# A change to a kernel

A Trainium2 kernel in raw Bass. Each change is traced through the code before it is run; then its result is given, and at the end why.

## The inputs

The reference program's inputs, by name, type and shape:

~~~text
x: float32 [6250, 128]
src: int32 [200000]
dst: int32 [200000]
edge_attr_3: float32 [200000, 3]
edge_type_50: int32 [200000]
edge_weight: float32 [200000]
L0_gnn_bases: float32 [4, 128, 128]
L0_gnn_comps: float32 [50, 4]
L0_gnn_alpha: float32 [50, 1]
L1_gnn_W_up0: float32 [32, 32]
L1_gnn_W_up1: float32 [32, 32]
L1_gnn_mlp_w0: float32 [8, 64]
L1_gnn_mlp_b0: float32 [64]
L1_gnn_mlp_w1: float32 [64, 64]
L1_gnn_mlp_b1: float32 [64]
L1_gnn_mlp_w2: float32 [64, 128]
L1_gnn_mlp_b2: float32 [128]
L1_gnn_W_out0: float32 [64, 32]
L1_gnn_W_out1: float32 [64, 32]
~~~

## The kernel

This version passes the check below. Parts that the changes do not touch are left out, as marked.

~~~python
import numpy as np
import concourse.bass as bass
import concourse.mybir as mybir
from contextlib import ExitStack
F32, BF16, I32 = mybir.dt.float32, mybir.dt.bfloat16, mybir.dt.int32
ALU = mybir.AluOpType
ACT = mybir.ActivationFunctionType
AXX = mybir.AxisListType.X
P = 128
D = 128
NODES = 6250
NT = -(-NODES // P) + 1
NPAD = NT * P
EDGES = 200000
TPS = 4
# ... lines 16 to 32 stand in the diff
MUL = 32
GSLOT = 4
GSLOT0 = 2
CHUNK = 16
NCH = TILES // CHUNK
EPS = 1e-5
DB = 5
SQ3 = 3.0 ** 0.5
def build(nc, a, out):
    ctx = ExitStack()
    with ctx:
        def sb(name, shape, dt=F32):
            return ctx.enter_context(nc.sbuf_tensor(name, shape, dt))
        def ps(name, shape, dt=F32):
            return ctx.enter_context(nc.psum_tensor(name, shape, dt))
        def sem(name):
            return ctx.enter_context(nc.semaphore(name))
        def dram(name, shape):
# ... lines 51 to 57 stand in the diff
        arena = sb("arena", [P, 12800])
        emb = arena
        rows_i = arena[:, 0:BLOCKS * 5 * P].bitcast(I32)
        src_rows = rows_i[:, 0:BLOCKS * P].rearrange("q (j e) -> q j e", j=BLOCKS)
        dst_rows = rows_i[:, BLOCKS * P:2 * BLOCKS * P].rearrange("q (j e) -> q j e", j=BLOCKS)
# ... lines 63 to 69 stand in the diff
        M0 = 2 * TPS * 2 * D
        hid0 = coef_mem[:, M0:M0 + 256]
# ... lines 72 to 84 left out
        wedge = gmem[:, 1024:2048].rearrange("p (s i x) -> p s i x", s=2, i=TPS)
        wsum = gmem[:, 2048:3072].rearrange("p (s x) -> p s x", s=2)
# ... lines 87 to 95 stand in the diff
        fold_in = arena[:, 0:2 * DB * 2 * D].rearrange("p (b t x) -> p b t x", b=2, t=DB)
        ulen, utmp = coef_mem[:, 0:COLS], coef_mem[:, COLS:2 * COLS]
        same = sb("same", [P, 2, TPS, P])
        zero = sb("zero", [P, 800])
        ident = sb("ident", [P, P])
        iota = sb("iota", [P, P])
# ... lines 102 to 110 stand in the diff
        flags = sb("flags", [1, 2], I32)
        st_edge = sb("st_edge", [P, RING, TPS, 6])
        gidx = sb("gidx", [P, RING, TPS], I32)
        sidx = sb("sidx", [P, TPS, TPS], I32)
# ... lines 115 to 125 left out
        ones = sb("ones", [P, P])
# ... lines 127 to 133 left out
        dinv = sb("dinv", [P, NT])
# ... lines 135 to 139 left out
        bank = [ps(f"bank{i}", [P, 512]) for i in range(8)]
# ... lines 141 to 143 left out
        zeroed = sem("zeroed")
# ... lines 145 to 149 left out
        hots, chunk_mm = sem("hots"), sem("chunk_mm")
        deg_mm, deg_row, deg_t = sem("deg_mm"), sem("deg_row"), sem("deg_t")
        vec_done, root_done = sem("vec_done"), sem("root_done")
        scale_done = sem("scale_done")
        wprep = sem("wprep")
        based, based_mm = sem("based"), sem("based_mm")
        ext_ok, ext_mm, viol_ok, viol_mm = sem("ext_ok"), sem("ext_mm"), sem("viol_ok"), sem("viol_mm")
        flag_ok = sem("flag_ok")
        typ_hots, coef_mm, coef_out = sem("typ_hots"), sem("coef_chunk_mm"), sem("coef_out")
        h_done, h_turned, hT_out, node_mm, node_ev = (sem(k) for k in ("h_done", "h_turned", "hT_out", "node_mm", "node_ev"))
# ... lines 160 to 168 stand in the diff
        pool_done = [sem("pool_done0"), sem("pool_done1")]
        st_out = sem("st_out")
        COUNTS = {
# ... lines 172 to 174 left out
            "f1": {"dve": "staged near_ok mids_ok", "pe": "h0_mm h1_mm w_mm summed", "act": "h0_ok h1_ok sum_ok", "pool": "let_go"},
            "g1": {"dve": "staged same_ok tmp_ok sidx_ok mids_ok", "pe": "spread ranked h0_mm h1_mm w_mm summed",
# ... lines 177 to 188 stand in the diff
                    eng.sem_inc(K[k][n], LEAD)
            for s in MORE[who]:
# ... lines 191 to 194 left out
        def steps(j, n):
            return j * RING + (n + LEAD)
        def hold(eng):
            eng.wait_ge(padded, 1)
# ... lines 199 to 209 left out
        def _(sp):
# ... lines 211 to 260 left out
            with sp.If(flag == 0):
# ... lines 262 to 264 left out
                    sp.wait_ge(F["summed"], steps(j, q - TPS + 1))
                    sp.dma_start(win[:, q % TPS, :], rows[bass.ds(node * NB, P), :]).then_inc(win_in[q % TPS], 16)
                def one_pass(j, loads):
                    for q in range(RING):
                        window(j, q)
                        if q % 4 == 3 and q // 4 < len(loads):
                            b = q // 4
                            sp.wait_ge(F["hot_ok"], steps(j, q + 1))
                            types(b, *loads[b])
                with sp.Fori(0, PASSES - 2) as j:
# ... lines 275 to 282 stand in the diff
                        sp.wait_ge(typ_hots, c * 2 + (b - 1 + LEAD))
                        types(b, c * (2 * TYPES) + b * TYPES)
                sp.wait_ge(typ_hots, NCH - 3 + LEAD)
# ... lines 286 to 310 stand in the diff
                sp.wait_ge(K["g1"]["w_mm"], STEPS + 1 + LEAD)
            sp.sem_inc(layer_done[1], 1)
            for k in range(NT // DB):
                if k >= 2:
                    sp.wait_ge(fold_c, (k - 1) * DB + LEAD)
                sp.dma_start(fold_in[:, k % 2, :, :], acc1[k * DB * P:(k + 1) * DB * P, :].rearrange("(t p) d -> p t d", p=P)).then_inc(ld_fold[k % 2], 16)
# ... lines 317 to 323 left out
        def _(pool):
            start(pool, "pool")
            IX = bass.IndirectOffsetOnAxis
            def gather(k, tab, gat, slots, j, s):
                pool.wait_ge(K[k]["staged"], steps(j, s + 1))
                pool.sem_inc(K[k]["let_go"], 1)
                for i in range(TPS):
                    pool.indirect_dma_start(gat[:, s % slots, i, :], None, tab, IX(ap=gidx[:, s % RING, i:i + 1], axis=0)).then_inc(got[k][s % slots], 16)
            def add_step(k, j, q):
                S = K[k]
# ... lines 334 to 345 stand in the diff
                        r = (NT - 1) * P + n * (P // LEAD)
                        pool.dma_start(acc[r:r + P // LEAD, 0:D], zero[0:P // LEAD, 0:D]).then_inc(s, 16)
# ... lines 348 to 352 left out
            with pool.Else():
                G = K["g0"]
# ... lines 355 to 362 left out
                        pool.wait_ge(G["summed"], steps(j, q))
# ... lines 364 to 370 left out
            with pool.If(flag == 0):
                F = K["f1"]
                prime("f1", [acc1])
                for s in range(GSLOT - 1):
                    gather("f1", xtab, gat1, GSLOT, 0, s)
                with pool.Fori(0, PASSES) as j:
# ... lines 377 to 388 stand in the diff
            with pool.Else():
                G = K["g1"]
# ... lines 391 to 393 left out
                with pool.Fori(0, PASSES) as j:
                    for q in range(RING):
                        pool.wait_ge(G["summed"], steps(j, q))
                        gather("g1", xtab, gat1, GSLOT, j, q + GSLOT - 1)
                        pool.wait_ge(G["sidx_ok"], steps(j, q + 1))
                        pool.wait_ge(G["sum_ok"], steps(j, q + 1))
                        for i in range(TPS):
                            pool.wait_ge(added["g1"][0], j * (16 * RING * TPS) + 16 * (q * TPS + i + LEAD))
                            pool.sem_inc(G["let_go"], 1)
                            pool.indirect_dma_start(acc1, IX(ap=sidx[:, q % TPS, i:i + 1], axis=0), sum_out[:, q % 2, i, :], None,
                                                    compute_op=ALU.add).then_inc(added["g1"][0], 16)
                        pool.wait_ge(added["g1"][0], j * (16 * RING * TPS) + 16 * ((q + 1) * TPS + LEAD))
                        pool.sem_inc(G["out_free"], 1)
# ... lines 407 to 410 left out
        def _(act):
            start(act, "act")
            C = nc.scalar.copy
# ... lines 414 to 426 left out
            def node_rows(base, w):
                def norm(n, b):
                    hold(act)
                    act.wait_ge(h_turned, n + (base - 1 + LEAD))
                    nc.scalar.activation(hrow[:, b, :], xn[:, bass.ds(n, 1), :].rearrange("p o d -> p (o d)"), ACT.Relu,
                                         bias=nbias[:, bass.ds(n, 1)], scale=rstd[:, bass.ds(n, 1)]).then_inc(h_done, 1)
# ... lines 433 to 454 left out
            with act.If(flag == 0):
                F = K["f0"]
                with act.Fori(0, PASSES) as j:
                    for q in range(RING):
                        act.wait_ge(F["m_mm"], steps(j, q + 1))
# ... lines 460 to 466 stand in the diff
                    for b in range(2):
                        hold(act)
                        act.wait_ge(coef_mm, c * 2 + (b + 1 + LEAD))
                        C(coef_mem[:, bass.ds(c * (2 * CHUNK * NB) + b * CHUNK * NB, CHUNK * NB)], bank[b][:, 0:CHUNK * NB]).then_inc(coef_out, 1)
                act.wait_ge(coef_out, NCH + LEAD)
                G = K["g0"]
                with act.Fori(0, PASSES) as j:
                    for q in range(RING):
                        hold(act)
                        act.wait_ge(got["g0"][q % GSLOT0], j * (16 * TPS * RING // GSLOT0) + 16 * TPS * (q // GSLOT0 + 1))
                        for i in range(TPS):
                            for b in range(NB):
                                g = gat0[:, q % GSLOT0, i, b * D:(b + 1) * D]
# ... lines 480 to 497 stand in the diff
                act.wait_ge(S["h1_mm"], steps(j, n))
# ... lines 499 to 519 stand in the diff
                        for h in range(2):
                            last = C(sum_out[:, q % 2, 2 * h:2 * h + 2, :], bank[h][:, :].rearrange("p (i x) -> p i x", i=2))
                        last.then_inc(G["sum_ok"], 1)
            with act.Fori(0, NT // 2) as t:
                for b in range(2):
                    act.wait_ge(fold_t, t * 2 + (b + 1 + LEAD))
# ... lines 526 to 528 left out
        def _(dve):
            start(dve, "dve")
            own = [0]
            def link(ins):
                own[0] += 1
                ins.then_inc(dve_own, 1)
                dve.wait_ge(dve_own, own[0])
# ... lines 536 to 545 left out
            V.memset(w_o[:, :, :], 0.0)
# ... lines 547 to 552 stand in the diff
            ids = BLOCKS * P
            dve.wait_ge(ld_src, 48)
            V.tensor_copy(arena[:, 0:ids], rows_i[:, 0:ids]).then_inc(rows_ok, 1)
            dve.wait_ge(ld_dst, 48)
            V.tensor_copy(arena[:, ids:2 * ids], rows_i[:, ids:2 * ids]).then_inc(rows_ok, 1)
# ... lines 558 to 591 left out
            V.tensor_scalar(dinv[:, :], bank[3][:, 0:NT], 1.0, None, ALU.max).then_inc(vec_done, 1)
# ... lines 593 to 595 left out
            link(V.tensor_tensor(dinv[:, :], dinv[:, :], dpos[:, :], ALU.mult))
            link(V.tensor_tensor(rstd[:, :], rstd[:, :], dinv[:, :], ALU.mult))
# ... lines 598 to 629 stand in the diff
            link(V.tensor_scalar(table[:, :], table[:, :], alpha[:, 0:1], None, ALU.mult))
# ... lines 631 to 659 left out
            def same_rows(k, j, q):
                S, L = K[k], int(k[1])
# ... lines 662 to 664 left out
            def scatter_rows(k, j, q):
                S, L = K[k], int(k[1])
                dve.wait_ge(S["sidx_ok"], steps(j, q))
                dve.wait_ge(S["ranked"], steps(j, q + 1))
                V.tensor_scalar(dupd[:, :], bank[3][:, TPS * (q % 2):TPS * (q % 2) + TPS], pcol[:, 2:3], pcol[:, 3:4], ALU.is_gt, ALU.mult).then_inc(S["tmp_ok"], 1)
                dve.wait_ge(S["tmp_ok"], steps(j, q + 1))
                V.tensor_tensor(sidx[:, q % TPS, :], dupd[:, :], st_edge[:, q % RING, :, L], ALU.max).then_inc(S["sidx_ok"], 1)
            def stage0(k, j, s, rows):
                c0 = j * (RING * TPS) + s * TPS
                last = V.tensor_copy(st_edge[:, s % RING, :, 0:2], edge[:, bass.ds(c0, TPS), 0:2])
                if rows:
                    last = V.tensor_copy(gidx[:, s % RING, :], edge[:, bass.ds(c0, TPS), 1])
# ... lines 677 to 689 stand in the diff
                m = mid[:, q % 2, :, :]
                mc = m[:, :, 2 * MUL:].rearrange("p i (c k) -> p i c k", c=3)
                unit = st_edge[:, q % RING, :, 2:5].unsqueeze(3).to_broadcast([P, TPS, 3, MUL])
                done = j * RING + (q + 1)
                dve.wait_ge(got[k][q % GSLOT], j * (16 * TPS * RING // GSLOT) + 16 * TPS * (q // GSLOT + 1))
                V.tensor_tensor(vdot[:, :, :, :], gv, unit, ALU.mult).then_inc(own[0], 1)
# ... lines 696 to 707 left out
            with dve.If(flag == 0):
                F = K["f0"]
                def hot(j, s):
# ... lines 711 to 713 left out
                    dve.wait_ge(F["coef_mm"], steps(j, s - 1))
# ... lines 715 to 721 stand in the diff
                    cf = bank[6 + s % 2][:, 0:TPS * NB].rearrange("p (i b) -> p i b", b=NB)
                    V.tensor_tensor(wedge[:, s % 2, :, :].rearrange("p i (n b) -> p i n b", b=NB),
                                    near[:, s % 2, :, :].unsqueeze(3).to_broadcast([P, TPS, WIN, NB]),
                                    cf.unsqueeze(2).to_broadcast([P, TPS, WIN, NB]), ALU.mult).then_inc(F["le_ok"], 1)
# ... lines 726 to 732 left out
                scatter_rows("f0", 0, 0)
                with dve.Fori(0, PASSES) as j:
                    for q in range(RING):
                        hold(dve)
                        dve.wait_ge(F["summed"], steps(j, q))
                        stage0("f0", j, q + 3, False)
                        hot(j, q + 2)
# ... lines 740 to 746 stand in the diff
                with dve.Fori(0, NCH // 2) as c:
                    for b in range(2):
                        dve.wait_ge(ld_typ[b], c * 16 + 16)
                        dve.wait_ge(coef_mm, c * 2 + (b - 1 + LEAD))
                        V.tensor_scalar(typ_hot[:, b, :], typ[:, b, :], pcol[0:64, 0:1], None, ALU.is_equal).then_inc(typ_hots, 1)
                dve.wait_ge(coef_mm, NCH + LEAD)
# ... lines 753 to 756 left out
                with dve.Fori(0, PASSES) as j:
                    for q in range(RING):
                        hold(dve)
# ... lines 760 to 789 stand in the diff
            link(V.tensor_tensor(gap, gap, gap, ALU.mult))
# ... lines 791 to 806 stand in the diff
                    dve.wait_ge(F["staged"], steps(j, s + 1))
                    V.tensor_tensor(near1[:, s % 2, :, :], iota[:, 0:WIN].unsqueeze(1).to_broadcast([P, TPS, WIN]),
                                    st_edge[:, s % RING, :, 5:6].to_broadcast([P, TPS, WIN]), ALU.is_equal).then_inc(F["near_ok"], 1)
                for s in range(GSLOT):
                    stage1("f1", 0, s)
                near_rows1(0, 0)
# ... lines 813 to 827 stand in the diff
                G = K["g1"]
                for s in range(GSLOT):
                    stage1("g1", 0, s)
                same_rows("g1", 0, 0)
# ... lines 832 to 837 stand in the diff
                        same_rows("g1", j, q + 1)
                        mids("g1", j, q)
                        dve.wait_ge(G["out_free"], steps(j, q - 2))
# ... lines 841 to 848 left out
        def _(pe):
            start(pe, "pe")
            T = nc.tensor
# ... lines 852 to 870 left out
            with pe.Fori(0, NCH // 2) as c:
                for b in range(2):
                    pe.wait_ge(hots, c * 2 + (b + 1 + LEAD))
                    for i in range(CHUNK):
                        last = T.matmul(bank[2][0:NT, 0:P], hi_hot[:, b, i, :], lo_hot[:, b, i, :], start=False, stop=False)
                    last.then_inc(chunk_mm, 1)
# ... lines 877 to 888 stand in the diff
                    pe.wait_ge(hT_out, n + (base - 1 + LEAD))
                    T.transpose(bank[6 + b][:, 0:P], hrow[:, b, :], ident[:, :]).then_inc(h_turned, 1)
                def prod(n, b):
                    pe.wait_ge(hT_out, n + (base + 1 + LEAD))
                    pe.wait_ge(node_ev, n + (base - 1 + LEAD))
# ... lines 894 to 901 left out
                    prod(NT - 2 + b, b)
# ... lines 903 to 911 stand in the diff
                S, L = K[k], int(k[1])
                pe.wait_ge(S["staged"], steps(j, q + 1))
                pe.wait_ge(S["same_ok"], steps(j, q))
# ... lines 915 to 917 left out
            def rank(k, j, q):
                S = K[k]
# ... lines 920 to 927 left out
                    pe.wait_ge(F["hot_ok"], steps(j, q + 1))
# ... lines 929 to 949 left out
                        pe.wait_ge(F["sum_ok"], steps(j, q - 1))
# ... lines 951 to 953 left out
            with pe.Else():
                G = K["g0"]
# ... lines 956 to 965 left out
                with pe.Fori(0, PASSES) as j:
                    for q in range(RING):
# ... lines 968 to 970 left out
                        pe.wait_ge(G["sum_ok"], steps(j, q - 1))
                        for i in range(TPS):
                            for b in range(NB):
                                last = T.matmul(bank[q % 2][:, i * D:(i + 1) * D], same[:, q % 2, i, :], gat0[:, q % GSLOT0, i, b * D:(b + 1) * D],
                                                start=(b == 0), stop=(b == NB - 1))
# ... lines 976 to 984 stand in the diff
                T.matmul(bank[6][:, 256:512], w_m1[:, :], hid0, start=True, stop=True).then_inc(S["h1_mm"], 1)
            def mlp_out(k, j, q):
                S = K[k]
                pe.wait_ge(S["mids_ok"], steps(j, q - 1))
# ... lines 989 to 993 left out
                last.then_inc(S["w_mm"], 1)
            with pe.If(flag == 0):
                F = K["f1"]
                mlp("f1", 0, 0)
# ... lines 998 to 1013 stand in the diff
                G = K["g1"]
                spread("g1", 0, 0)
# ... lines 1016 to 1025 left out
                        pe.wait_ge(G["sum_ok"], steps(j, q))
# ... lines 1027 to 1056 left out
def constants():
    p = np.arange(P)
    pcol = np.zeros((P, 8), np.float32)
    pcol[:, 0] = p
    pcol[:, 1] = 2.0 ** (63 - p)
    pcol[:, 2] = 2.5 * 2.0 ** (63 - p)
# ... lines 1063 to 1069 stand in the diff
    from concourse.bass_utils import run_bass_kernel_spmd
    nc = bacc.Bacc("TRN2", target_bir_lowering=False, num_devices=1)
# ... lines 1072 to 1077 left out
~~~

## The check

Each version is built for the chip and then run in the instruction-level simulator with its race detector on. The run must end, and the outputs must be finite and agree with the reference within bounds. A version can fail by a data race, a semaphore race, a deadlock, NaN or inf, wrong values, a read of memory that it has not written, or a refusal by the build. The simulator fills memory that was never written with NaN and refuses most reads of bytes that still belong to an earlier tile.

## Change 1, to the kernel above

~~~diff
--- before.py
+++ after.py
@@ -16,17 +16,18 @@
 RING = 8
 GROUPS = 16
 TILES = 1568
-TPG = TILES // GROUPS
 PASSES = TILES // (TPS * RING)
 STEPS = TILES // TPS
 BLOCKS = 13
 COLS = BLOCKS * P
 WIN = P // 4
 LEAD = 4
-EPG = TPG * P
+QUARTER = STEPS // 4
+STEP_EDGES = TPS * P
+ACCS = 2 * TPS
+EARLY = 8
 PAD_NODE = NODES
 NB = 4
-EMB_PARTS = [(n * 3200, (n + 1) * 3200) for n in range(4)]
 NREL = 50
 CENTERS = 8
 HID = 64
@@ -51,7 +52,7 @@
             return nc.dram_tensor(name, shape, F32, kind="Internal").ap()
         ytab = dram("ytab", [NPAD, NB * D])
         xtab = dram("xtab", [NPAD, D])
-        acc0 = [dram(f"acc0_{i}", [NPAD, D]) for i in range(TPS)]
+        acc0 = [dram(f"acc0_{i}", [NPAD, D]) for i in range(ACCS)]
         acc1 = dram("acc1", [NPAD, 2 * D])
         xn = sb("xn", [P, NT, D])
         edge = sb("edge", [P, COLS, 6])
@@ -63,7 +64,7 @@
         attr_rows = arena[:, 2 * BLOCKS * P:5 * BLOCKS * P].rearrange("q (j e) -> q j e", j=BLOCKS)
         TY0 = BLOCKS * 5 * P
         typ = arena[0:64, TY0:TY0 + 2 * CHUNK * P].bitcast(I32).rearrange("q (b e) -> q b e", b=2)
-        accin = arena[:, 0:2 * TPS * DB * D].rearrange("p (b r x) -> p b r x", b=2, r=TPS)
+        accin = arena[:, 0:2 * ACCS * DB * D].rearrange("p (b r x) -> p b r x", b=2, r=ACCS)
         coef_mem = sb("coef_mem", [P, COLS * NB])
         coef = coef_mem[:, :].rearrange("p (t b) -> p t b", b=NB)
         mid = coef_mem[:, 0:2 * TPS * 2 * D].rearrange("p (s i x) -> p s i x", s=2, i=TPS)
@@ -87,9 +88,9 @@
         win = gmem[:, 3072:3584].rearrange("p (s x) -> p s x", s=TPS)
         near = gmem[:, 3584:3840].rearrange("p (s i x) -> p s i x", s=2, i=TPS)
         near1 = coef_mem[:, M0 + 1408:M0 + 1664].rearrange("p (s i x) -> p s i x", s=2, i=TPS)
-        wbase1 = coef_mem[:, 0:TILES // 2]
-        wbase0 = coef_mem[:, 1024:1024 + STEPS]
-        emb_tmp = coef_mem[:, 0:3200]
+        wbase = coef_mem[:, 0:STEPS]
+        wgap = coef_mem[:, 512:512 + STEPS - QUARTER]
+        above = coef_mem[:, M0 + 1664:M0 + 1920]
         node_out = gmem[:, 0:2 * 512].rearrange("p (b x) -> p b x", b=2)
         sum_out = sb("sum_out", [P, 2, TPS, 2 * D])
         sum_out0 = sum_out[:, :, :, :].rearrange("p s i x -> p (s i x)").rearrange("p (s i x) -> p s i x", s=TPS, i=TPS)
@@ -102,9 +103,8 @@
         pcol = sb("pcol", [P, 8])
         lo_f = sum_out[:, :, :, :].rearrange("p s i x -> p (s i x)")[:, 0:COLS]
         hi_f = sb("hi_f", [P, COLS])
-        local0 = hi_f
         base_row = sb("base_row", [1, 400], I32)
-        fidx_all = sb("fidx_all", [P, STEPS // 2])
+        fidx_all = sb("fidx_all", [P, QUARTER])
         fidx = sb("fidx", [P, 4], I32)
         ext = sb("ext", [P, 8])
         ext_t = sb("ext_t", [8, 2])
@@ -160,9 +160,9 @@
         st_tab = [sem("st_tab0"), sem("st_tab1")]
         ld_acc = [sem("ld_acc0"), sem("ld_acc1")]
         acc_used, x_done = sem("acc_used"), sem("x_done")
-        blk = [sem(f"blk{n}") for n in range(4)]
+        blk = [sem(f"blk{n}") for n in range(5)]
         layer_in = sem("layer_in")
-        emb_ld, emb_v, emb_a = sem("emb_ld"), sem("emb_v"), sem("emb_a")
+        emb_ld, emb_b, emb_v, emb_a, emb_ok = (sem(k) for k in ("emb_ld", "emb_b", "emb_v", "emb_a", "emb_ok"))
         ld_fold = [sem("ld_fold0"), sem("ld_fold1")]
         fold_t, fold_c, fold_mm = sem("fold_t"), sem("fold_c"), sem("fold_mm")
         layer_done = [sem("layer_done0"), sem("layer_done1")]
@@ -177,12 +177,13 @@
                    "act": "h0_ok h1_ok sum_ok", "pool": "out_free let_go"},
         }
         K = {k: {n: sem(f"{n}_{k}") for names in v.values() for n in names.split()} for k, v in COUNTS.items()}
-        added = {k: [sem(f"added{i}_{k}") for i in range(TPS if k in ("f0", "g0") else 1)] for k in K}
+        added0, added1 = [sem(f"added0_{i}") for i in range(ACCS)], [sem("added1")]
+        added = {"f0": added0, "g0": added0, "f1": added1, "g1": added1}
         got = {k: [sem(f"got{i}_{k}") for i in range(GSLOT0 if k == "g0" else GSLOT)] for k in ("g0", "f1", "g1")}
         win_in = [sem(f"win_in{i}") for i in range(TPS)]
-        mids_own = {k: [sem(f"mids_own{n}_{k}") for n in range(4)] for k in ("f1", "g1")}
-        MORE = {"pe": [chunk_mm, node_mm, h_turned, fold_t, fold_mm, coef_mm], "act": [hT_out, node_ev, coef_out, fold_c],
-                "dve": [x_done, acc_used, hots, typ_hots], "pool": [], "sp": []}
+        mids_own = [sem(f"mids_own{n}") for n in range(4)]
+        MORE = {"pe": [chunk_mm, node_mm, h_turned, fold_t, fold_mm, coef_mm], "act": [hT_out, node_ev, coef_out, fold_c, emb_a, emb_ok],
+                "dve": [x_done, acc_used, hots, typ_hots, emb_b, emb_v], "pool": [], "sp": []}
         def start(eng, who):
             for k, v in COUNTS.items():
                 for n in v.get(who, "").split():
@@ -275,8 +276,9 @@
                     one_pass(j, [(j * (2 * TYPES) + 2 * TYPES, TYPES), (j * (2 * TYPES) + 3 * TYPES, TYPES)])
                 one_pass(PASSES - 2, [((NCH - 2) * TYPES, TYPES), ((NCH - 1) * TYPES, LASTTYPES)])
                 one_pass(PASSES - 1, [(0, TYPES)])
-                for i in range(TPS):
-                    sp.wait_ge(added["f0"][i], 16 * (STEPS + LEAD))
+                sp.wait_ge(F["hot_ok"], STEPS + 2 + LEAD)
+                for i in range(ACCS):
+                    sp.wait_ge(added["f0"][i], 16 * (STEPS // 2 + LEAD))
             with sp.Else():
                 with sp.Fori(1, NCH // 2 - 1) as c:
                     for b in range(2):
@@ -286,25 +288,37 @@
                 types(0, (NCH - 2) * TYPES)
                 sp.wait_ge(typ_hots, NCH - 2 + LEAD)
                 types(1, (NCH - 1) * TYPES, LASTTYPES)
-                for i in range(TPS):
-                    sp.wait_ge(added["g0"][i], 16 * (STEPS + LEAD))
+                sp.wait_ge(typ_hots, NCH + LEAD)
+                for i in range(ACCS):
+                    sp.wait_ge(added["g0"][i], 16 * (STEPS // 2 + LEAD))
             sp.sem_inc(layer_done[0], 1)
             def bring(k, b):
-                for r in range(TPS):
+                for r in range(ACCS):
                     sp.dma_start(accin[:, b, r, :].rearrange("p (t d) -> p t d", t=DB),
                                  acc0[r][bass.ds(k * (DB * P), DB * P), :].rearrange("(t p) d -> p t d", p=P)).then_inc(ld_acc[b], 16)
             with sp.Fori(0, NT // DB // 2) as k:
                 for b in range(2):
                     sp.wait_ge(acc_used, k * 2 + (b - 1 + LEAD))
                     bring(k * 2 + b, b)
+            def weights(p0, p1):
+                for g in range(GROUPS):
+                    c, m = g // 4, g % 4
+                    e0, n = c * QUARTER * STEP_EDGES, min(p1, PASSES - (c == 3))
+                    w = a["edge_weight"][e0 + p0 * 1024:e0 + n * 1024].rearrange("(j m e) -> m j e", m=4, e=256)
+                    sp.dma_start(emb[CENTERS * g:CENTERS * (g + 1), p0 * 256:n * 256].rearrange("p (j e) -> p j e", e=256),
+                                 w[m:m + 1].to_broadcast([CENTERS, n - p0, 256])).then_inc(emb_ld, 16)
+            sp.wait_ge(acc_used, NT // DB + LEAD)
+            weights(0, EARLY)
             tables(xtab, D, NT)
-            sp.wait_ge(emb_v, 1)
-            for g in range(GROUPS):
-                n = min(EPG, EDGES - g * EPG)
-                sp.dma_start(emb[CENTERS * g:CENTERS * (g + 1), 0:n],
-                             a["edge_weight"].rearrange("(o e) -> o e", o=1)[:, g * EPG:g * EPG + n].to_broadcast([CENTERS, n])).then_inc(emb_ld, 16)
+            weights(EARLY, PASSES)
+            for m in range(2):
+                e0 = EDGES // 1024 * 1024 + m * 256
+                n = min(256, EDGES - e0)
+                r = CENTERS * (12 + m)
+                sp.dma_start(emb[r:r + CENTERS, (PASSES - 1) * 256:(PASSES - 1) * 256 + n],
+                             a["edge_weight"].rearrange("(o e) -> o e", o=1)[:, e0:e0 + n].to_broadcast([CENTERS, n])).then_inc(emb_ld, 16)
             with sp.If(flag == 0):
-                sp.wait_ge(added["f1"][0], 16 * (STEPS // 2 + LEAD))
+                sp.wait_ge(added["f1"][0], 16 * (QUARTER + LEAD))
                 sp.wait_ge(K["f1"]["w_mm"], STEPS + 1 + LEAD)
             with sp.Else():
                 sp.wait_ge(added["g1"][0], 16 * (TILES + LEAD))
@@ -334,12 +348,13 @@
                 pool.wait_ge(S["sidx_ok"], steps(j, q + 1))
                 pool.wait_ge(S["sum_ok"], steps(j, q + 1))
                 for i in range(TPS):
-                    pool.wait_ge(added[k][i], j * (16 * RING) + 16 * (q + LEAD))
+                    n = q % 2 * TPS + i
+                    pool.wait_ge(added[k][n], j * (16 * RING // 2) + 16 * (q // 2 + LEAD))
                     pool.sem_inc(S["out_free" if i == TPS - 1 else "let_go"], 1)
-                    pool.indirect_dma_start(acc0[i], IX(ap=sidx[:, q % TPS, i:i + 1], axis=0),
-                                            sum_out0[:, q % TPS, i, :], None, compute_op=ALU.add).then_inc(added[k][i], 16)
+                    pool.indirect_dma_start(acc0[n], IX(ap=sidx[:, q % TPS, i:i + 1], axis=0),
+                                            sum_out0[:, q % TPS, i, :], None, compute_op=ALU.add).then_inc(added[k][n], 16)
             flag = window_flag(pool)
-            pool.wait_ge(zeroed, 16 * (TPS + 1))
+            pool.wait_ge(zeroed, 16 * (ACCS + 1))
             def prime(k, accs):
                 for acc, s in zip(accs, added[k]):
                     for n in range(LEAD):
@@ -377,12 +392,12 @@
                     for q in range(RING):
                         pool.wait_ge(F["mids_ok"], steps(j, q))
                         gather("f1", xtab, gat1, GSLOT, j, q + GSLOT - 1)
-                        if q % 2:
-                            h = q // 2
-                            pool.wait_ge(F["sum_ok"], j * (RING // 2) + (h + 1 + LEAD))
-                            pool.wait_ge(added["f1"][0], j * (16 * RING // 2) + 16 * (h + LEAD))
+                        if q % 4 == 3:
+                            h = q // 4
+                            pool.wait_ge(F["sum_ok"], j * 2 + (h + 1 + LEAD))
+                            pool.wait_ge(added["f1"][0], j * 32 + 16 * (h + LEAD))
                             pool.sem_inc(F["let_go"], 1)
-                            pool.indirect_dma_start(acc1, IX(ap=fidx[:, h:h + 1], axis=0), sum_out[:, h % 2, 0, :], None,
+                            pool.indirect_dma_start(acc1, IX(ap=fidx[:, h:h + 1], axis=0), sum_out[:, h, 0, :], None,
                                                     compute_op=ALU.add).then_inc(added["f1"][0], 16)
                 for n in range(GSLOT):
                     pool.wait_ge(got["f1"][n], 16 * TPS * (STEPS // GSLOT + (n < GSLOT - 1)))
@@ -460,7 +475,7 @@
                         act.wait_ge(F["summed"], steps(j, q - 1))
                         C(wsum[:, q % 2, :], bank[4 + q % 2][:, :]).then_inc(F["m_ok"], 1)
                         act.wait_ge(F["summed"], steps(j, q + 1))
-                        act.wait_ge(F["out_free"], steps(j, q - 2))
+                        act.wait_ge(F["out_free"], steps(j, q - 1))
                         C(sum_out0[:, q % TPS, :, :], bank[q % 2][:, :].rearrange("p (i x) -> p i x", i=TPS)).then_inc(F["sum_ok"], 1)
             with act.Else():
                 with act.Fori(0, NCH // 2) as c:
@@ -480,18 +495,20 @@
                                 last = nc.scalar.mul(g, g, coef_mem[:, bass.ds(j * (RING * TPS * NB) + (q * TPS + i) * NB + b, 1)])
                         last.then_inc(G["scaled"], 1)
                         act.wait_ge(G["summed"], steps(j, q + 1))
-                        act.wait_ge(G["out_free"], steps(j, q - 2))
+                        act.wait_ge(G["out_free"], steps(j, q - 1))
                         C(sum_out0[:, q % TPS, :, :], bank[q % 2][:, :].rearrange("p (i x) -> p i x", i=TPS)).then_inc(G["sum_ok"], 1)
             act.wait_ge(pool_done[0], 1)
             roots(rstd[:, :], 4)
             act.wait_ge(scale_done, 2)
             node_rows(NT, D)
-            for n, (lo, hi) in enumerate(EMB_PARTS):
-                act.wait_ge(emb_v, 2 + n)
-                nc.scalar.activation(emb[:, lo:hi], emb[:, lo:hi], ACT.Square, bias=pcol[:, 4:5], scale=float(CENTERS - 1)).then_inc(emb_a, 1)
-            for n, (lo, hi) in enumerate(EMB_PARTS):
-                act.wait_ge(emb_a, n + 1)
-                nc.scalar.activation(emb[:, lo:hi], emb[:, lo:hi], ACT.Exp, scale=-0.5).then_inc(emb_a, 1)
+            def radial(p):
+                w = emb[:, bass.ds(p * 256, 256)]
+                hold(act)
+                act.wait_ge(emb_v, p + (1 + LEAD))
+                nc.scalar.activation(w, w, ACT.Square, bias=pcol[:, 4:5], scale=float(CENTERS - 1)).then_inc(emb_a, 1)
+                hold(act)
+                act.wait_ge(emb_a, p + (1 + LEAD))
+                nc.scalar.activation(w, w, ACT.Exp, scale=-0.5).then_inc(emb_ok, 1)
             def mlp(S, j, n):
                 act.wait_ge(S["h0_mm"], steps(j, n))
                 nc.scalar.activation(hid0, bank[6][:, 0:256], ACT.Silu, bias=b_m[:, 0:1]).then_inc(S["h0_ok"], 1)
@@ -499,21 +516,27 @@
                 nc.scalar.activation(hid1, bank[6][:, 256:512], ACT.Silu, bias=b_m[:, 1:2]).then_inc(S["h1_ok"], 1)
             with act.If(flag == 0):
                 F = K["f1"]
+                radial(0)
                 mlp(F, 0, 1)
                 act.wait_ge(added["f1"][0], 16 * LEAD)
                 with act.Fori(0, PASSES) as j:
                     for q in range(RING):
+                        if q == 4:
+                            radial(j + 1)
                         mlp(F, j, q + 2)
-                        if q % 2:
-                            h = q // 2
+                        if q % 4 == 3:
+                            h = q // 4
                             act.wait_ge(F["summed"], steps(j, q + 1))
-                            act.wait_ge(added["f1"][0], j * (16 * RING // 2) + 16 * (h - 1 + LEAD))
-                            C(sum_out[:, h % 2, 0, :], bank[h % 2][:, 0:2 * D]).then_inc(F["sum_ok"], 1)
+                            act.wait_ge(added["f1"][0], j * 32 + 16 * (h - 1 + LEAD))
+                            C(sum_out[:, h, 0, :], bank[h][:, 0:2 * D]).then_inc(F["sum_ok"], 1)
             with act.Else():
                 G = K["g1"]
+                radial(0)
                 mlp(G, 0, 1)
                 with act.Fori(0, PASSES) as j:
                     for q in range(RING):
+                        if q == 4:
+                            radial(j + 1)
                         mlp(G, j, q + 2)
                         act.wait_ge(G["summed"], steps(j, q + 1))
                         act.wait_ge(G["out_free"], steps(j, q - 1))
@@ -547,6 +570,7 @@
             V.memset(table[:, :], 0.0)
             V.memset(alpha[:, :], 0.0)
             V.memset(edge[:, :, 5], 0.0)
+            V.memset(emb[:, (PASSES - 1) * 256:], 0.0)
             V.memset(zero[:, :], 0.0)
             V.memset(zero_b[:, :], 0.0)
             V.memset(ones[:, :], 1.0).then_inc(padded, 1)
@@ -598,32 +622,22 @@
             V.scalar_tensor_tensor(nbias[:, :], mean, -1.0, rstd[:, :], ALU.mult, ALU.mult).then_inc(scale_done, 1)
             dve.wait_ge(turned_out, 20)
             dve.wait_ge(based_mm, 1)
-            V.tensor_copy(wbase0, bank[0][:, 0:STEPS])
-            for h in range(2):
-                last = V.tensor_copy(wbase1[:, h * TPG * 4:(h + 1) * TPG * 4], bank[1 + h][:, 0:TPG * 4])
-            link(V.tensor_copy(base_row[0:1, 0:STEPS], bank[0][0:1, 0:STEPS]))
-            V.memset(local0[:, TILES:COLS], 0.0)
-            V.tensor_tensor(local0[:, 0:TILES].rearrange("p (s i) -> p s i", i=TPS), edge[:, 0:TILES, 1].rearrange("p (s i) -> p s i", i=TPS),
-                            wbase0.unsqueeze(2).to_broadcast([P, STEPS, TPS]), ALU.subtract)
-            l1 = edge[:, 0:TILES, 5].rearrange("p (s i) -> p s i", i=2)
-            V.tensor_tensor(l1, edge[:, 0:TILES, 1].rearrange("p (s i) -> p s i", i=2),
-                            wbase1.unsqueeze(2).to_broadcast([P, TILES // 2, 2]), ALU.subtract)
-            by = wbase1.rearrange("p (h c j) -> p c j h", h=RING // 2, c=4)
+            link(V.tensor_copy(wbase, bank[0][:, 0:STEPS]))
+            V.tensor_copy(base_row[0:1, 0:STEPS], bank[0][0:1, 0:STEPS])
+            link(V.tensor_tensor(edge[:, 0:TILES, 5].rearrange("p (s i) -> p s i", i=TPS), edge[:, 0:TILES, 1].rearrange("p (s i) -> p s i", i=TPS),
+                                 wbase.unsqueeze(2).to_broadcast([P, STEPS, TPS]), ALU.subtract))
             for c in range(4):
                 r = slice(WIN * c, WIN * (c + 1))
-                V.tensor_scalar(fidx_all[r, :].rearrange("p (j h) -> p j h", h=RING // 2), by[r, c], pcol[r, 5:6], None, ALU.add)
-            link(V.tensor_tensor(lo_f[:, 0:(GROUPS - 1) * PASSES], wbase1[:, PASSES:], wbase1[:, 0:(GROUPS - 1) * PASSES], ALU.subtract))
+                V.tensor_scalar(fidx_all[r, :], wbase[r, c * QUARTER:(c + 1) * QUARTER], pcol[r, 5:6], None, ALU.add)
+            link(V.tensor_tensor(wgap, wbase[:, QUARTER:], wbase[:, 0:STEPS - QUARTER], ALU.subtract))
             MX, MN = ALU.max, ALU.min
-            V.tensor_reduce(ext[:, 0:1], local0[:, 0:TILES], AXX, MX)
-            V.tensor_reduce(ext[:, 1:2], local0[:, 0:TILES], AXX, MN)
-            V.tensor_reduce(ext[:, 2:3], edge[:, 0:TILES, 5], AXX, MX)
-            V.tensor_reduce(ext[:, 3:4], edge[:, 0:TILES, 5], AXX, MN)
-            link(V.tensor_reduce(ext[:, 4:5], lo_f[:, 0:(GROUPS - 1) * PASSES], AXX, MN))
-            link(V.tensor_scalar(ext[:, 1:2], ext[:, 1:2], -1.0, None, ALU.mult))
-            V.tensor_scalar(ext[:, 3:5], ext[:, 3:5], -1.0, None, ALU.mult).then_inc(ext_ok, 1)
+            V.tensor_reduce(ext[:, 0:1], edge[:, 0:TILES, 5], AXX, MX)
+            V.tensor_reduce(ext[:, 1:2], edge[:, 0:TILES, 5], AXX, MN)
+            link(V.tensor_reduce(ext[:, 2:3], wgap, AXX, MN))
+            V.tensor_scalar(ext[:, 1:3], ext[:, 1:3], -1.0, None, ALU.mult).then_inc(ext_ok, 1)
             dve.wait_ge(ext_mm, 1)
-            link(V.tensor_reduce(ext_t[0:5, 0:1], bank[0][0:5, 0:P], AXX, MX))
-            V.tensor_scalar(ext_t[0:5, 1:2], ext_t[0:5, 0:1], pcol[0:5, 6:7], None, ALU.is_gt).then_inc(viol_ok, 1)
+            link(V.tensor_reduce(ext_t[0:3, 0:1], bank[0][0:3, 0:P], AXX, MX))
+            V.tensor_scalar(ext_t[0:3, 1:2], ext_t[0:3, 0:1], pcol[0:3, 6:7], None, ALU.is_gt).then_inc(viol_ok, 1)
             dve.wait_ge(viol_mm, 1)
             V.tensor_copy(flags[0:1, 0:1], bank[1][0:1, 0:1]).then_inc(flag_ok, 1)
             dve.wait_ge(ld_w, 16 * 19)
@@ -677,13 +691,12 @@
                 last.then_inc(K[k]["staged"], 1)
             def stage1(k, j, s):
                 q = s % RING
-                for g in range(2):
-                    c0 = (j + s // RING) * 2 + (2 * q + g) * TPG
-                    V.tensor_copy(st_edge[:, q, 2 * g:2 * g + 2, :], edge[:, bass.ds(c0, 2), :])
-                    last = V.tensor_copy(gidx[:, q, 2 * g:2 * g + 2], edge[:, bass.ds(c0, 2), 0])
+                c0 = (j + s // RING) * (2 * TPS) + (q % 4 * QUARTER + q // 4) * TPS
+                V.tensor_copy(st_edge[:, q, :, :], edge[:, bass.ds(c0, TPS), :])
+                last = V.tensor_copy(gidx[:, q, :], edge[:, bass.ds(c0, TPS), 0])
                 last.then_inc(K[k]["staged"], 1)
             def mids(k, j, q):
-                S, own = K[k], mids_own[k]
+                S, own = K[k], mids_own
                 w = bank[4 + q % 2][:, :].rearrange("p (i x) -> p i x", i=TPS)
                 g = gat1[:, q % GSLOT, :, :]
                 gv = g[:, :, MUL:].rearrange("p i (c k) -> p i c k", c=3)
@@ -715,7 +728,7 @@
                     V.tensor_scalar(thot[:, s % 2, :], typ[:, b, (s % 4) * TPS * P:(s % 4 + 1) * TPS * P], pcol[0:64, 0:1], None, ALU.is_equal).then_inc(F["hot_ok"], 1)
                 def near_rows(j, s):
                     V.tensor_tensor(near[:, s % 2, :, :], iota[:, 0:WIN].unsqueeze(1).to_broadcast([P, TPS, WIN]),
-                                    local0[:, bass.ds(j * (RING * TPS) + s * TPS, TPS)].unsqueeze(2).to_broadcast([P, TPS, WIN]), ALU.is_equal).then_inc(F["near_ok"], 1)
+                                    edge[:, bass.ds(j * (RING * TPS) + s * TPS, TPS), 5:6].to_broadcast([P, TPS, WIN]), ALU.is_equal).then_inc(F["near_ok"], 1)
                 def edge_weights(j, s):
                     dve.wait_ge(F["near_ok"], steps(j, s + 1))
                     dve.wait_ge(F["coef_mm"], steps(j, s + 1))
@@ -740,7 +753,7 @@
                         near_rows(j, q + 1)
                         same_rows("f0", j, q + 1)
                         edge_weights(j, q + 1)
-                        dve.wait_ge(F["out_free"], steps(j, q - 1))
+                        dve.wait_ge(F["out_free"], steps(j, q))
                         scatter_rows("f0", j, q + 1)
             with dve.Else():
                 G = K["g0"]
@@ -760,30 +773,28 @@
                         dve.wait_ge(G["summed"], steps(j, q))
                         stage0("g0", j, q + GSLOT0, True)
                         same_rows("g0", j, q + 1)
-                        dve.wait_ge(G["out_free"], steps(j, q - 1))
+                        dve.wait_ge(G["out_free"], steps(j, q))
                         scatter_rows("g0", j, q + 1)
             dve.wait_ge(layer_done[0], 1)
             with dve.Fori(0, NT // DB // 2) as k:
                 for b in range(2):
                     kk = k * 2 + b
-                    dve.wait_ge(ld_acc[b], k * (16 * TPS) + 16 * TPS)
+                    dve.wait_ge(ld_acc[b], k * (16 * ACCS) + 16 * ACCS)
                     w = accin[:, b, :, :]
-                    V.tensor_tensor(w[:, 0, :], w[:, 0, :], w[:, 1, :], ALU.add)
-                    V.tensor_tensor(w[:, 2, :], w[:, 2, :], w[:, 3, :], ALU.add).then_inc(blk[0], 1)
-                    dve.wait_ge(blk[0], kk + 1)
-                    V.tensor_tensor(w[:, 0, :], w[:, 0, :], w[:, 2, :], ALU.add).then_inc(blk[1], 1)
-                    dve.wait_ge(blk[1], kk + 1)
+                    for n, half in enumerate((4, 2, 1)):
+                        V.tensor_tensor(w[:, 0:half, :], w[:, 0:half, :], w[:, half:2 * half, :], ALU.add).then_inc(blk[n], 1)
+                        dve.wait_ge(blk[n], kk + 1)
                     w3 = w[:, 0, :].rearrange("p (t d) -> p t d", t=DB)
-                    V.tensor_tensor(w3, w3, dinv[:, bass.ds(kk * DB, DB)].unsqueeze(2).to_broadcast([P, DB, D]), ALU.mult).then_inc(blk[2], 1)
-                    dve.wait_ge(blk[2], kk + 1)
+                    V.tensor_tensor(w3, w3, dinv[:, bass.ds(kk * DB, DB)].unsqueeze(2).to_broadcast([P, DB, D]), ALU.mult).then_inc(blk[3], 1)
+                    dve.wait_ge(blk[3], kk + 1)
                     xb = xn[:, bass.ds(kk * DB, DB), :]
                     V.tensor_tensor(xb, xb, w3, ALU.add).then_inc(acc_used, 1)
                     dve.wait_ge(acc_used, kk + (1 + LEAD))
                     for t in range(DB):
                         last = V.bn_stats(stats[:, bass.ds(kk * DB + t, 1), :].rearrange("p o s -> p (o s)"),
                                           xn[:, bass.ds(kk * DB + t, 1), :].rearrange("p o d -> p (o d)"))
-                    last.then_inc(blk[3], 1)
-            dve.wait_ge(blk[3], NT // DB)
+                    last.then_inc(blk[4], 1)
+            dve.wait_ge(blk[4], NT // DB)
             V.tensor_tensor(mean, stats[:, :, 1], stats[:, :, 4], ALU.add)
             V.tensor_tensor(var, stats[:, :, 2], stats[:, :, 5], ALU.add)
             link(V.tensor_tensor(gap, stats[:, :, 1], stats[:, :, 4], ALU.subtract))
@@ -791,16 +802,19 @@
             V.tensor_scalar(mean, mean, 0.5, None, ALU.mult)
             link(V.scalar_tensor_tensor(var, gap, D / 4.0, var, ALU.mult, ALU.add))
             V.tensor_scalar(rstd[:, :], var, 1.0 / D, EPS, ALU.mult, ALU.add).then_inc(vec_done, 1)
-            V.memset(emb[:, :], 0.0).then_inc(emb_v, 1)
             dve.wait_ge(root_done, 4)
             link(V.reciprocal(rstd[:, :], rstd[:, :]))
             V.scalar_tensor_tensor(nbias[:, :], mean, -1.0, rstd[:, :], ALU.mult, ALU.mult).then_inc(scale_done, 1)
+            def bounded(p):
+                w = emb[:, bass.ds(p * 256, 256)]
+                V.tensor_scalar(above, w, 1.0, 1e9, ALU.is_gt, ALU.mult)
+                hold(dve)
+                V.tensor_scalar(w, w, 0.0, 1.0, ALU.max, ALU.min).then_inc(emb_b, 1)
+                hold(dve)
+                dve.wait_ge(emb_b, p + (1 + LEAD))
+                V.tensor_tensor(w, w, above, ALU.add).then_inc(emb_v, 1)
             dve.wait_ge(emb_ld, 16 * GROUPS)
-            for n, (lo, hi) in enumerate(EMB_PARTS):
-                link(V.tensor_scalar(emb_tmp[:, 0:hi - lo], emb[:, lo:hi], 1.0, 1e9, ALU.is_gt, ALU.mult))
-                link(V.tensor_scalar(emb[:, lo:hi], emb[:, lo:hi], 0.0, 1.0, ALU.max, ALU.min))
-                V.tensor_tensor(emb[:, lo:hi], emb[:, lo:hi], emb_tmp[:, 0:hi - lo], ALU.add).then_inc(emb_v, 1)
-                dve.wait_ge(emb_v, n + 2)
+            bounded(0)
             with dve.If(flag == 0):
                 F = K["f1"]
                 def near_rows1(j, s):
@@ -813,15 +827,18 @@
                 dve.wait_ge(added["f1"][0], 16 * LEAD)
                 with dve.Fori(0, PASSES) as j:
                     for q in range(RING):
+                        if q == 2:
+                            dve.wait_ge(emb_ld, 16 * (2 * GROUPS + 2))
+                            bounded(j + 1)
                         hold(dve)
                         dve.wait_ge(F["summed"], steps(j, q))
                         dve.wait_ge(F["mids_ok"], steps(j, q))
                         stage1("f1", j, q + GSLOT)
-                        if q % 2 == 0:
-                            h = q // 2
+                        if q % 4 == 0:
+                            h = q // 4
                             hold(dve)
-                            dve.wait_ge(added["f1"][0], j * (16 * RING // 2) + 16 * (h - 3 + LEAD))
-                            V.tensor_copy(fidx[:, h:h + 1], fidx_all[:, bass.ds(j * (RING // 2) + h, 1)])
+                            dve.wait_ge(added["f1"][0], j * 32 + 16 * (h - 1 + LEAD))
+                            V.tensor_copy(fidx[:, h:h + 1], fidx_all[:, bass.ds(j * 2 + h, 1)])
                         near_rows1(j, q + 1)
                         mids("f1", j, q)
             with dve.Else():
@@ -832,6 +849,9 @@
                 scatter_rows("g1", 0, 0)
                 with dve.Fori(0, PASSES) as j:
                     for q in range(RING):
+                        if q == 2:
+                            dve.wait_ge(emb_ld, 16 * (2 * GROUPS + 2))
+                            bounded(j + 1)
                         hold(dve)
                         dve.wait_ge(G["summed"], steps(j, q))
                         stage1("g1", j, q + GSLOT)
@@ -877,12 +897,7 @@
             T.matmul(bank[2][0:NT, 0:P], zero_b[:, 0:NT], zero_b[:, :], start=False, stop=True).then_inc(deg_mm, 1)
             pe.wait_ge(deg_row, 1)
             T.transpose(bank[3][:, 0:NT], deg[:, :], ident[0:NT, 0:NT]).then_inc(deg_t, 1)
-            half = GROUPS * PASSES // 2
-            T.matmul(bank[0][:, 0:STEPS], ones[0:1, :], edge[0:1, 0:TILES:TPS, 1], start=True, stop=True)
-            T.matmul(bank[1][:, 0:half], ones[0:1, :], edge[0:1, 0:TILES // 2:2, 1], start=True, stop=True)
-            pe.wait_ge(deg_mm, 1)
-            pe.wait_ge(scale_done, 1)
-            T.matmul(bank[2][:, 0:half], ones[0:1, :], edge[0:1, TILES // 2:TILES:2, 1], start=True, stop=True).then_inc(based_mm, 1)
+            T.matmul(bank[0][:, 0:STEPS], ones[0:1, :], edge[0:1, 0:TILES:TPS, 1], start=True, stop=True).then_inc(based_mm, 1)
             def node_product(base, weights, w, extra=None):
                 def turn(n, b):
                     pe.wait_ge(h_done, n + (base + 1))
@@ -903,9 +918,9 @@
             pe.wait_ge(ld_w, 16 * 19)
             node_product(0, bases[:, :, :].rearrange("p b d -> p (b d)"), NB * D)
             pe.wait_ge(ext_ok, 1)
-            T.transpose(bank[0][0:5, 0:P], ext[:, 0:5], ident[:, :]).then_inc(ext_mm, 1)
+            T.transpose(bank[0][0:3, 0:P], ext[:, 0:3], ident[:, :]).then_inc(ext_mm, 1)
             pe.wait_ge(viol_ok, 1)
-            T.matmul(bank[1][0:1, 0:1], ext_t[0:5, 1:2], ones[0:5, 0:1], start=True, stop=True).then_inc(viol_mm, 1)
+            T.matmul(bank[1][0:1, 0:1], ext_t[0:3, 1:2], ones[0:3, 0:1], start=True, stop=True).then_inc(viol_mm, 1)
             flag = window_flag(pe)
             pe.wait_ge(layer_in, 1)
             def spread(k, j, q):
@@ -976,9 +991,10 @@
                         last.then_inc(G["summed"], 1)
             pe.wait_ge(wprep, 1)
             node_product(NT, w_up[:, :], D)
-            pe.wait_ge(emb_a, 2 * len(EMB_PARTS))
             def mlp(k, j, q):
                 S = K[k]
+                if q % RING == 0:
+                    pe.wait_ge(emb_ok, j + (q // RING + 1 + LEAD))
                 pe.wait_ge(S["h1_ok"], steps(j, q))
                 T.matmul(bank[6][:, 0:256], w_m0[:, q % RING, :], emb[:, bass.ds((j + q // RING) * 256, 256)], start=True, stop=True).then_inc(S["h0_mm"], 1)
                 pe.wait_ge(S["h0_ok"], steps(j, q + 1))
@@ -998,16 +1014,15 @@
                 mlp_out("f1", 0, 0)
                 with pe.Fori(0, PASSES) as j:
                     for q in range(RING):
-                        h = q // 2
+                        h, c = q // 4, q % 4
                         mlp("f1", j, q + 1)
                         pe.wait_ge(F["near_ok"], steps(j, q + 1))
-                        if q % 2 == 0:
-                            pe.wait_ge(F["sum_ok"], j * (RING // 2) + (h - 1 + LEAD))
+                        if c == 0:
+                            pe.wait_ge(F["sum_ok"], j * 2 + (h - 1 + LEAD))
                         pe.wait_ge(F["mids_ok"], steps(j, q + 1))
                         for i in range(TPS):
-                            c = 2 * (q % 2) + i // 2
-                            last = T.matmul(bank[h % 2][WIN * c:WIN * (c + 1), 0:2 * D], near1[:, q % 2, i, :], mid[:, q % 2, i, :],
-                                            start=(i % 2 == 0), stop=(i % 2 == 1))
+                            last = T.matmul(bank[h][WIN * c:WIN * (c + 1), 0:2 * D], near1[:, q % 2, i, :], mid[:, q % 2, i, :],
+                                            start=(i == 0), stop=(i == TPS - 1))
                         last.then_inc(F["summed"], 1)
                         mlp_out("f1", j, q + 1)
             with pe.Else():
@@ -1063,7 +1078,7 @@
     pcol[:, 3] = (NT - 1) * P + p
     pcol[:, 4] = -(p % CENTERS)
     pcol[:, 5] = p % WIN
-    pcol[0:5, 6] = [WIN - 1, 0, WIN - 1, 0, -WIN]
+    pcol[0:3, 6] = [WIN - 1, 0, -WIN]
     return {"c_ident": np.eye(P, dtype=np.float32), "c_iota": np.tile(p.astype(np.float32), (P, 1)), "c_pcol": pcol}
 def kernel(**inputs):
     import concourse.bacc as bacc
~~~

### Trace

1. Hunks in the diff's order.
- Constants: `TPG`, `EPG` and `EMB_PARTS` go; `QUARTER`=98, `STEP_EDGES`=512, `ACCS`=8 and `EARLY`=8 come.
- `acc0` grows to 8 DRAM tables, and `accin` to 8 rows per half.
- `wbase`, `wgap` and `above` are views in `coef_mem`; `local0` gives way to `edge[:, :, 5]`.
- `blk` has 5 semaphores; `emb_b` and `emb_ok` are new; `mids_own` is shared; `MORE` gains entries.
- SP: accumulator waits, `bring` over 8, and weights in two batches plus a tail on `emb_ld`.
- Pool: scatter by `n = q % 2 * TPS + i`; f1 adds once per four steps.
- ACT: `out_free` waits, `radial(p)`, f1 evacuation at `q % 4 == 3`.
- DVE: a memset of the `emb` tail, window bases, 3 extents, `stage1`, an 8-way tree, `bounded(p)`, `fidx`.
- PE: one base matmul, 3-row checks, an `emb_ok` wait in `mlp`, f1 summing into `bank[h]`.
- Host: `pcol[0:3, 6]`.

2. Sizes. STEPS=392 and PASSES=49, so 4*98=392 closes. `accin` is 2*8*5*128=10240 columns out of 12800. `coef_mem` has 6656 columns; `wgap` takes 512..806 and `above` takes 3712..3968, directly after `near1` at 3456..3712. The views between are partly left out, and no printed view overlaps `above`.

3. Accumulators. Step q of f0 uses tables (q%2)*4+i, and each table gets 196 adds. The wait for q=0, j=0 is 16*4, the primed value; q=2 waits 16*5; the last, j=48 q=7, waits 48*64+16*7=3184, which is 16*(195+4). SP ends on 16*(196+4). Each add waits for all earlier adds on its own semaphore. `sum_out0` has four slots. The copy for step q waits `out_free` at `steps(j, q - 1)`, meaning steps up to q-2 were released. Release of q-2 followed a wait on the add of q-4, whose slot q reuses. That closes. `sidx` for step q+1 waits `steps(j, q)`; release of q-1 followed completion of q-3, and q+1 reuses slot q-3. That closes.

4. Tree. `for n, half in enumerate((4, 2, 1))` uses `blk[0..2]`, each waited at kk+1; `blk[3]` and `blk[4]` follow. `ld_acc[b]` waits k*128+128, and `bring` waits `acc_used` before reusing a half, so no later load can help meet that wait.

5. Window checks. The three columns are maximum local, negated minimum and negated minimum gap, against 31, 0 and -32. `fidx_all` for chunk c takes `wbase` at c*98 onward, and trip j half h takes column 2j+h. PE puts step q into `bank[h]` at partitions 32c with h=q//4 and c=q%4. `stage1` takes step c*98+2j+h. Those three agree. Evacuation of `bank[h]` at `q % 4 == 3` is followed by the matching `sum_ok` wait, j*2+(h-1+LEAD), before that bank is restarted one pass later. Closed.

6. Does `V.memset(emb[:, (PASSES - 1) * 256:], 0.0)` meet another user of the arena? It covers 12288..12800. `typ` covers 8320..12416 on partitions 0..63, so 128 columns coincide. The first `types` loads are left out, so their order against the memset is open. Later, groups 0 to 11 are loaded again in full, and the tail rows that need zeros lie on partitions 96 and up.

7. Radial pipeline. `bounded(j + 1)` runs at q=2, `radial(j + 1)` at q=4, and PE needs it at `mlp(j, 8)`, issued at q=7. The counts are p+1+LEAD throughout. The last trip j=48 handles p=49, columns 12544..12800, which the memset wrote. PE's first wait is 1+LEAD, supplied by `radial(0)`. No cycle appears.

8. Which loads does `dve.wait_ge(emb_ld, 16 * GROUPS)` mean? It wants 256, the sixteen DMAs of `weights(0, EARLY)`. SP then runs `tables(xtab, D, NT)`, then `weights(EARLY, PASSES)` with sixteen more DMAs and two tail DMAs, all with `.then_inc(emb_ld, 16)`. The total is 34*16=544. Nothing printed makes SP wait for 256, or for DVE to have passed its wait, before the second batch.

9. Could `tables` supply that order? Its body is left out, but it stores layer 1 products, made by ACT and PE from `scale_done`, which DVE signals before its `emb_ld` wait. ACT's node rows and PE's `node_product(NT, ...)` run before the radial work, so nothing they signal depends on the `emb_ld` wait. Having been issued earlier on SP's queue does not help: the Trainium skill, on DMA, states that completion is not FIFO per issuing engine, and that with two DMAs in flight on one semaphore a later one's engine completions can fill the count. For example, fifteen early DMAs plus sixteen increments from a late one make 256. In the old code the wait of 256 was the whole total, so only those sixteen could meet it. Here different increments can meet it. The printed passing waits keep that discipline: `got` is split by slot, `win_in` by slot, `ld_acc` by half. The suspicion stands. The later wait for 16*34 is the full total and is sound.

10. Does the weight layout agree with `stage1`? Old `stage1` read tiles 2j+(2q+g)*98, and old `emb` group g held tiles from 98g; so `w_m0[:, q, :]` must select groups 2q and 2q+1. New group g holds c=g//4, m=g%4, that is step 98c+2j+m//2. For q=1, `w_m0[:, 1, :]` still takes groups 2 and 3: c=0, m=2 and 3, step 2j+1. New `stage1` at q=1 takes c0=8j+392, step 98+2j. These are different edges. For q=4 the MLP uses groups 8 and 9, step 196+2j, while `stage1` takes step 2j+1. Only q=0 (groups 0 and 1) and q=7 (groups 14 and 15: step 294+2j+1) agree.

11. Is there a remap elsewhere? `mlp` still says `w_m0[:, q % RING, :]`, and no hunk touches how `w_m0` is filled. The tail rows `CENTERS * (12 + m)` follow the same c=g//4 layout. So six of eight steps multiply messages by another edge's radial weights: finite and wrong, in both branches, on every schedule.

12. Weighing. Two faults stand. The wrong pairing of `w_m0` with `stage1` is certain, but it shows only when outputs are compared. The shared `emb_ld` wait is met earlier in the run, at `bounded(0)`, where a race detector can object before any comparison. If the detector treats DMAs of one queue as ordered, wrong values would be the result instead. The memset against `typ` stays open because the lines are left out. The forecast is failure, first as a semaphore race on `emb_ld`, with wrong values as the next candidate.

Verdict before the run: it fails with a semaphore race (chance of passing: 3 in 100).

### Result

The version failed with a semaphore race.

~~~text
SemaphoreRace: SP (I-786) increments semaphore 151:emb_ld from 256 to 272 and is not ordered after DVE (I-4878)'s wait for it >= 256, which can be met by SP (I-741) (incremented it to 16), SP (I-742) (incremented it to 32), SP (I-743) (incremented it to 48), SP (I-744) (incremented it to 64), SP (I-745) (incremented it to 80), SP (I-746) (incremented it to 96), SP (I-747) (incremented it to 112), SP (I-748) (incremented it to 128), SP (I-749) (incremented it to 144), SP (I-750) (incremented it to 160), SP (I-751) (incremented it to 176), SP (I-752) (incremented it to 192), SP (I-753) (incremented it to 208), SP (I-754) (incremented it to 224), SP (I-755) (incremented it to 240), SP (I-756) (incremented it to 256) and also by SP (I-742) (incremented it to 32), SP (I-743) (incremented it to 48), SP (I-744) (incremented it to 64), SP (I-745) (incremented it to 80), SP (I-746) (incremented i
~~~

## Trying a fix

Steps 8 and 9 found the race: SP's I-786 takes `emb_ld` from 256 to 272, unordered with DVE's wait in I-4878. The later eighteen loads need their own semaphore. Steps 10 and 11 found the pairing fault: `w_m0` needs slot 2*(q%4)+q//4 for the step that `stage1` takes.

~~~diff
--- before.py
+++ after.py
@@ -163,5 +163,5 @@
         blk = [sem(f"blk{n}") for n in range(5)]
         layer_in = sem("layer_in")
-        emb_ld, emb_b, emb_v, emb_a, emb_ok = (sem(k) for k in ("emb_ld", "emb_b", "emb_v", "emb_a", "emb_ok"))
+        emb_ld, emb_rest, emb_b, emb_v, emb_a, emb_ok = (sem(k) for k in ("emb_ld", "emb_rest", "emb_b", "emb_v", "emb_a", "emb_ok"))
         ld_fold = [sem("ld_fold0"), sem("ld_fold1")]
         fold_t, fold_c, fold_mm = sem("fold_t"), sem("fold_c"), sem("fold_mm")
@@ -301,5 +301,5 @@
                     sp.wait_ge(acc_used, k * 2 + (b - 1 + LEAD))
                     bring(k * 2 + b, b)
-            def weights(p0, p1):
+            def weights(p0, p1, loaded):
                 for g in range(GROUPS):
                     c, m = g // 4, g % 4
@@ -307,9 +307,9 @@
                     w = a["edge_weight"][e0 + p0 * 1024:e0 + n * 1024].rearrange("(j m e) -> m j e", m=4, e=256)
                     sp.dma_start(emb[CENTERS * g:CENTERS * (g + 1), p0 * 256:n * 256].rearrange("p (j e) -> p j e", e=256),
-                                 w[m:m + 1].to_broadcast([CENTERS, n - p0, 256])).then_inc(emb_ld, 16)
+                                 w[m:m + 1].to_broadcast([CENTERS, n - p0, 256])).then_inc(loaded, 16)
             sp.wait_ge(acc_used, NT // DB + LEAD)
-            weights(0, EARLY)
+            weights(0, EARLY, emb_ld)
             tables(xtab, D, NT)
-            weights(EARLY, PASSES)
+            weights(EARLY, PASSES, emb_rest)
             for m in range(2):
                 e0 = EDGES // 1024 * 1024 + m * 256
@@ -317,5 +317,5 @@
                 r = CENTERS * (12 + m)
                 sp.dma_start(emb[r:r + CENTERS, (PASSES - 1) * 256:(PASSES - 1) * 256 + n],
-                             a["edge_weight"].rearrange("(o e) -> o e", o=1)[:, e0:e0 + n].to_broadcast([CENTERS, n])).then_inc(emb_ld, 16)
+                             a["edge_weight"].rearrange("(o e) -> o e", o=1)[:, e0:e0 + n].to_broadcast([CENTERS, n])).then_inc(emb_rest, 16)
             with sp.If(flag == 0):
                 sp.wait_ge(added["f1"][0], 16 * (QUARTER + LEAD))
@@ -829,5 +829,5 @@
                     for q in range(RING):
                         if q == 2:
-                            dve.wait_ge(emb_ld, 16 * (2 * GROUPS + 2))
+                            dve.wait_ge(emb_rest, 16 * (GROUPS + 2))
                             bounded(j + 1)
                         hold(dve)
@@ -851,5 +851,5 @@
                     for q in range(RING):
                         if q == 2:
-                            dve.wait_ge(emb_ld, 16 * (2 * GROUPS + 2))
+                            dve.wait_ge(emb_rest, 16 * (GROUPS + 2))
                             bounded(j + 1)
                         hold(dve)
@@ -997,5 +997,5 @@
                     pe.wait_ge(emb_ok, j + (q // RING + 1 + LEAD))
                 pe.wait_ge(S["h1_ok"], steps(j, q))
-                T.matmul(bank[6][:, 0:256], w_m0[:, q % RING, :], emb[:, bass.ds((j + q // RING) * 256, 256)], start=True, stop=True).then_inc(S["h0_mm"], 1)
+                T.matmul(bank[6][:, 0:256], w_m0[:, q % 4 * 2 + q % RING // 4, :], emb[:, bass.ds((j + q // RING) * 256, 256)], start=True, stop=True).then_inc(S["h0_mm"], 1)
                 pe.wait_ge(S["h0_ok"], steps(j, q + 1))
                 T.matmul(bank[6][:, 256:512], w_m1[:, :], hid0, start=True, stop=True).then_inc(S["h1_mm"], 1)
~~~

Each wait now asks for its semaphore's whole total, 256 on `emb_ld` and 288 on `emb_rest`, so no foreign increment can meet it. The new slot picks groups 4c+2h and 4c+2h+1, the edges of `stage1`. One semaphore is added, while the change saved two net. What remains is a later fault in the layer 1 loops, which the first run never reached, or a left-out view that meets `above`; neither shows in the printed lines. Chance of passing: 77 in 100.

The patched version passed the check.

The pass confirms that the separate totals, 256 and 288, cure the `emb_ld` race; it was not run on a chip. "Need their own semaphore" is too strong: an SP wait for 256 before the second batch would also do. The new `w_m0` slot was not tested alone and is inferred from the old pairing, since its filling is left out. The forecast errs on `above`: the printed `coef_mem[:, :]` view, `coef`, contains it.

## Why change 1 failed

The deciding rule, from the settled semantics of a count: an increment that a wait does not count, that the waiter has not already waited for and that could fill the count in place of one it counts, must be ordered after the wait or after the increments it counted. Before the change one batch was the semaphore's whole total, so nothing was left over.

The second fault's rule: the groups that a `w_m0` slot selects must hold the edges that `stage1` takes in that step.

On a chip, the Trainium skill's DMA page says, of two DMAs in flight on one semaphore a later one's completions can fill a shared count.

The trace in hindsight. The forecast of the first run was right, and steps 8 and 9 decided it. One statement in step 2 is false: the printed view `coef` spans all of `coef_mem`, so it does overlap `above`; the message does not concern that overlap. Step 9 rested on the left-out body of `tables`; the message settles that it supplies no order that the detector accepts for these increments. Step 6 left the memset against the first `types` loads open; the failure did not settle it, and the patched version, which keeps that memset, passed. The recount in steps 10 and 11 holds, though the filling of `w_m0` is left out: for q = 0 to 7 `stage1` calls for slots 0, 2, 4, 6, 1, 3, 5, 7, so only q=0 and q=7 agreed. The patched version selects those slots. Wrong values were never seen in a run.

To carry over. When one batch of DMAs is split into an early and a late part on the same semaphore, check that a wait for the early count cannot be met with increments of the late part; the same queue does not order them. When tiles are regrouped among steps, recheck which rows each step's weights select.
